# Buffer counts for the layer-norm scratch pool and the transposed projection tile in the attention loop's side streams

A Trainium2 kernel in Tile, reviewed for correctness before it was run.

## The reference

~~~python
import numpy as np
import jax
import jax.numpy as jnp
def _softmax(x, axis=-1):
    return jax.nn.softmax(x, axis=axis)
def _gelu(x):
    return jax.nn.gelu(x, approximate=True)
def _silu(x):
    return jax.nn.silu(x)
def _sigmoid(x):
    return jax.nn.sigmoid(x)
def _layernorm(x, axis=-1, eps=1e-05):
    m = jnp.mean(x, axis=axis, keepdims=True)
    v = jnp.var(x, axis=axis, keepdims=True)
    return (x - m) / jnp.sqrt(v + eps)
def _scatter_add(tgt, idx, src, axis=0):
    return tgt.at[idx].add(src)
def _segment_sum(src, seg, n):
    return jax.ops.segment_sum(src, seg, n)
kernel_name = 'mk_xattn_seq_d1_seqx_r2_996935'
def setup_inputs(seed: int=0):
    np.random.seed(seed)
    _w = jnp.asarray
    def _rec_inputs():
        import jax
        import jax.numpy as jnp
        _rk = jax.random.key(seed)
        x = 7.22e-05 + 1 * jax.random.normal(jax.random.fold_in(_rk, 1), (1, 4096, 512), jnp.float32)
        _lenS = 4096 - jax.random.randint(jax.random.fold_in(_rk, 7), (1,), 0, max(1, 4096 // 4) + 1, jnp.int32)
        _lenS2 = 3202 - jax.random.randint(jax.random.fold_in(_rk, 8), (1,), 0, max(1, 3202 // 4) + 1, jnp.int32)
        _ctx_1024P = jax.random.normal(jax.random.fold_in(_rk, 11), (1, 16, 512), jnp.float32)
        _ctx_1024c = jax.random.dirichlet(jax.random.fold_in(_rk, 511), 0.3 * jnp.ones((16,), jnp.float32), (1, 3202))
        _ctx_1024t = jnp.einsum('bsk,bkd->bsd', _ctx_1024c, _ctx_1024P)
        _ctx_1024t = _ctx_1024t * jax.lax.rsqrt(jnp.mean(jnp.square(_ctx_1024t)) + 1e-12) * 0.953939
        ctx_1024 = 4.13588e-05 + 0.999923 * (_ctx_1024t + 0.3 * jax.random.normal(jax.random.fold_in(_rk, 611), (1, 3202, 512), jnp.float32))
        itok_BxS2_4_31999 = jax.random.randint(jax.random.fold_in(_rk, 12), (1, 3202), 4, 16000, jnp.int32)
        _ctxb_2048x64P = jax.random.normal(jax.random.fold_in(_rk, 13), (1, 16, 64), jnp.float32)
        _ctxb_2048x64c = jax.random.dirichlet(jax.random.fold_in(_rk, 513), 0.3 * jnp.ones((16,), jnp.float32), (1, 3202))
        _ctxb_2048x64t = jnp.einsum('bsk,bkd->bsd', _ctxb_2048x64c, _ctxb_2048x64P)
        _ctxb_2048x64t = _ctxb_2048x64t * jax.lax.rsqrt(jnp.mean(jnp.square(_ctxb_2048x64t)) + 1e-12) * 0.953939
        ctxb_2048x64 = 0.50053 + 0.288505 * (_ctxb_2048x64t + 0.3 * jax.random.normal(jax.random.fold_in(_rk, 613), (1, 3202, 64), jnp.float32))
        return (x, ctx_1024, itok_BxS2_4_31999, ctxb_2048x64)
    x, ctx_1024, itok_BxS2_4_31999, ctxb_2048x64 = _rec_inputs()
    def _L0_xattn_setup():
        import jax, jax.numpy as jnp
        import numpy as np
        BATCH, T, H, S, P, NH = (4, 1024, 512, 64, 64, 8)
        HD = H // NH
        def _layernorm(x, g, b):
            mu = jnp.mean(x, axis=-1, keepdims=True)
            var = jnp.mean((x - mu) ** 2, axis=-1, keepdims=True)
            return (x - mu) * jax.lax.rsqrt(var + 1e-05) * g + b
        def _mha(q_in, kv_in, W_qkv, b_qkv, W_o, b_o):
            Wq, Wk, Wv = jnp.split(W_qkv, 3, axis=0)
            bq, bk, bv = jnp.split(b_qkv, 3, axis=0)
            def heads(x, W, b):
                y = x @ W.T + b
                return y.reshape(y.shape[0], y.shape[1], NH, HD).transpose(0, 2, 1, 3)
            q, k, v = (heads(q_in, Wq, bq), heads(kv_in, Wk, bk), heads(kv_in, Wv, bv))
            scores = jnp.einsum('bhqd,bhkd->bhqk', q, k) * (1.0 / np.sqrt(HD))
            attn = jax.nn.softmax(scores, axis=-1)
            out = jnp.einsum('bhqk,bhkd->bhqd', attn, v)
            out = out.transpose(0, 2, 1, 3).reshape(q_in.shape)
            return out @ W_o.T + b_o
        key = jax.random.key(seed)
        ks = jax.random.split(key, 16)
        sH = 1.0 / np.sqrt(H)
        d = {}
        d['builder_state'] = jax.random.normal(ks[0], (BATCH, T, H), jnp.float32)
        d['base_state'] = jax.random.normal(ks[1], (BATCH, T, H), jnp.float32)
        d['input_ids'] = jax.random.randint(ks[2], (BATCH, T), 0, 16000)
        d['program_probs'] = jax.random.uniform(ks[3], (BATCH, T, P), jnp.float32)
        d['A'] = jax.random.normal(ks[4], (S, S), jnp.float32) * (0.5 / np.sqrt(S))
        d['Bmat'] = jax.random.normal(ks[5], (H, S), jnp.float32) * sH
        d['Cmat'] = jax.random.normal(ks[6], (S, H), jnp.float32) * (1.0 / np.sqrt(S))
        d['W_in'] = jax.random.normal(ks[7], (H, H), jnp.float32) * sH
        d['b_in'] = jnp.zeros((H,), jnp.float32)
        d['W_qkv'] = jax.random.normal(ks[8], (3 * H, H), jnp.float32) * sH
        d['b_qkv'] = jnp.zeros((3 * H,), jnp.float32)
        d['W_o'] = jax.random.normal(ks[9], (H, H), jnp.float32) * sH
        d['b_o'] = jnp.zeros((H,), jnp.float32)
        d['W_prog'] = jax.random.normal(ks[10], (H, P), jnp.float32) * (1.0 / np.sqrt(P))
        d['b_prog'] = jnp.zeros((H,), jnp.float32)
        d['g1'] = jnp.ones((H,), jnp.float32)
        d['beta1'] = jnp.zeros((H,), jnp.float32)
        d['g2'] = jnp.ones((H,), jnp.float32)
        d['beta2'] = jnp.zeros((H,), jnp.float32)
        return d
    _L0_xattn_all = _L0_xattn_setup()
    _L0_xattn_in = {k: v for k, v in _L0_xattn_all.items() if k in ('A', 'Bmat', 'Cmat', 'W_in', 'b_in', 'W_qkv', 'b_qkv', 'W_o', 'b_o', 'W_prog', 'b_prog', 'g1', 'beta1', 'g2', 'beta2')}
    del _L0_xattn_all
    return {'x': x, 'ctx_1024': ctx_1024, 'itok_BxS2_4_31999': itok_BxS2_4_31999, 'ctxb_2048x64': ctxb_2048x64, 'L0_xattn_A': _L0_xattn_in['A'], 'L0_xattn_Bmat': _L0_xattn_in['Bmat'], 'L0_xattn_Cmat': _L0_xattn_in['Cmat'], 'L0_xattn_W_in': _L0_xattn_in['W_in'], 'L0_xattn_b_in': _L0_xattn_in['b_in'], 'L0_xattn_W_qkv': _L0_xattn_in['W_qkv'], 'L0_xattn_b_qkv': _L0_xattn_in['b_qkv'], 'L0_xattn_W_o': _L0_xattn_in['W_o'], 'L0_xattn_b_o': _L0_xattn_in['b_o'], 'L0_xattn_W_prog': _L0_xattn_in['W_prog'], 'L0_xattn_b_prog': _L0_xattn_in['b_prog'], 'L0_xattn_g1': _L0_xattn_in['g1'], 'L0_xattn_beta1': _L0_xattn_in['beta1'], 'L0_xattn_g2': _L0_xattn_in['g2'], 'L0_xattn_beta2': _L0_xattn_in['beta2']}
def reference(x, ctx_1024, itok_BxS2_4_31999, ctxb_2048x64, L0_xattn_A, L0_xattn_Bmat, L0_xattn_Cmat, L0_xattn_W_in, L0_xattn_b_in, L0_xattn_W_qkv, L0_xattn_b_qkv, L0_xattn_W_o, L0_xattn_b_o, L0_xattn_W_prog, L0_xattn_b_prog, L0_xattn_g1, L0_xattn_beta1, L0_xattn_g2, L0_xattn_beta2):
    import jax
    import jax.numpy as jnp
    def _L0_xattn_ref(builder_state, base_state, input_ids, program_probs, A, Bmat, Cmat, W_in, b_in, W_qkv, b_qkv, W_o, b_o, W_prog, b_prog, g1, beta1, g2, beta2):
        import jax, jax.numpy as jnp
        import numpy as np
        BATCH, T, H, S, P, NH = (4, 1024, 512, 64, 64, 8)
        HD = H // NH
        def _layernorm(x, g, b):
            mu = jnp.mean(x, axis=-1, keepdims=True)
            var = jnp.mean((x - mu) ** 2, axis=-1, keepdims=True)
            return (x - mu) * jax.lax.rsqrt(var + 1e-05) * g + b
        def _mha(q_in, kv_in, W_qkv, b_qkv, W_o, b_o):
            Wq, Wk, Wv = jnp.split(W_qkv, 3, axis=0)
            bq, bk, bv = jnp.split(b_qkv, 3, axis=0)
            def heads(x, W, b):
                y = x @ W.T + b
                return y.reshape(y.shape[0], y.shape[1], NH, HD).transpose(0, 2, 1, 3)
            q, k, v = (heads(q_in, Wq, bq), heads(kv_in, Wk, bk), heads(kv_in, Wv, bv))
            scores = jnp.einsum('bhqd,bhkd->bhqk', q, k) * (1.0 / np.sqrt(HD))
            attn = jax.nn.softmax(scores, axis=-1)
            out = jnp.einsum('bhqk,bhkd->bhqd', attn, v)
            out = out.transpose(0, 2, 1, 3).reshape(q_in.shape)
            return out @ W_o.T + b_o
        residual = builder_state
        x = _layernorm(builder_state, g1, beta1)
        base_n = _layernorm(base_state, g1, beta1)
        x = residual + _mha(x, base_n, W_qkv, b_qkv, W_o, b_o)
        residual = x
        xn = _layernorm(x, g2, beta2)
        U = (xn @ W_in.T + b_in) @ Bmat
        def step(s, u_t):
            s = jax.nn.silu(s @ A.T) + u_t
            return (s, s)
        _, states = jax.lax.scan(step, jnp.zeros((builder_state.shape[0], S), U.dtype), U.transpose(1, 0, 2))
        ssm_out = jnp.einsum('tbs,sh->bth', states, Cmat)
        x = residual + ssm_out
        mod = program_probs.mean(axis=1) @ W_prog.T + b_prog
        return x + mod[:, None, :]
    x = _L0_xattn_ref(x, ctx_1024, itok_BxS2_4_31999, ctxb_2048x64, L0_xattn_A, L0_xattn_Bmat, L0_xattn_Cmat, L0_xattn_W_in, L0_xattn_b_in, L0_xattn_W_qkv, L0_xattn_b_qkv, L0_xattn_W_o, L0_xattn_b_o, L0_xattn_W_prog, L0_xattn_b_prog, L0_xattn_g1, L0_xattn_beta1, L0_xattn_g2, L0_xattn_beta2)
    return x
_drawn_inputs = setup_inputs
def setup_inputs(seed=0):
    import zlib
    import numpy as np
    out = dict(_drawn_inputs(seed))
    spreads = {'L0_xattn_b_in': (0.0, 0.1),
     'L0_xattn_b_qkv': (0.0, 0.1),
     'L0_xattn_b_o': (0.0, 0.1),
     'L0_xattn_b_prog': (0.0, 0.1),
     'L0_xattn_g1': (1.0, 0.2),
     'L0_xattn_beta1': (0.0, 0.1),
     'L0_xattn_g2': (1.0, 0.2),
     'L0_xattn_beta2': (0.0, 0.1)}
    factors = {}
    for name, (base, spread) in spreads.items():
        noise = np.random.default_rng([zlib.crc32(name.encode()), seed]).standard_normal(out[name].shape)
        drawn = base * np.exp(spread * noise) if base else spread * noise
        out[name] = jnp.asarray(drawn.astype(out[name].dtype))
    for name, factor in factors.items():
        out[name] = (out[name] * factor).astype(out[name].dtype)
    return out
~~~

## The kernel before

This version deadlocked:

~~~text
DeadlockException: Deadlock detected!
Tile xh_y384_4610 (needed by I-4612, InstActivation from kernel.py::113) is waiting for a slot of tag 'xh' of pool 'ln' (bufs=2); all of that tag's slots are held by xh_x2_1_4245, xh_y256_4411.
Tile v_1_2_0_4875 (needed by I-4876, InstDMACopy from kernel.py::642) is waiting for a slot of tag 'v' of pool 'kp' (bufs=13); all of that tag's slots are held by v_1_1_0_4240, v_1_1_10_4493, v_1_1_11_4513, v_1_1_12_4545, v_1_1_1_4265, v_1_1_2_4287, v_1_1_3_4313, v_1_1_4_4335, v_1_1_5_4363, v_1_1_6_4383, v_1_1_7_4405, v_1_1_8_4438, v_1_1_9_4461.
If the tiles on a line above must be live at the same time, raise bufs= for their tag or give some of them another tag.
  line 895, in kernel: with _tile.TileContext(nc) as tc:
~~~

~~~python
from contextlib import ExitStack
import concourse.bass as bass
import concourse.tile as tile
from concourse import mybir
from concourse.masks import make_identity
from concourse._compat import with_exitstack
F32 = mybir.dt.float32
BF16 = mybir.dt.bfloat16
I32 = mybir.dt.int32
AF = mybir.ActivationFunctionType
ALU = mybir.AluOpType
AX = mybir.AxisListType
PSUM = bass.MemoryType.PSUM
DRAM = bass.MemoryType.DRAM
T, S2, H, NH, HD, NS = 4096, 3202, 512, 8, 64, 64
P = 128
NC = H // P
NCH = 26
CK = 124
NDC = NCH // 2
GC = 4
QB = 512
NQB = T // QB
NT = QB // P
QU = QB // 2
LAG = 3
EPS = 1e-5
L = 16
WARM = 8
NCK = T // L // 2
TOL = 2.0**-21
def keys(c):
    return CK if c < GC else CK - 1
def key0(c):
    return c * (CK - 1) + min(c, GC)
@with_exitstack
def xattn_ssm_kernel(
    ctx: ExitStack,
    tc: tile.TileContext,
    x: bass.AP,
    ctx_in: bass.AP,
    ctxb: bass.AP,
    at: bass.AP,
    bmat: bass.AP,
    cmat: bass.AP,
    w_in: bass.AP,
    b_in: bass.AP,
    wqkv_t: bass.AP,
    b_qkv: bass.AP,
    wo_t: bass.AP,
    b_o: bass.AP,
    wprog_t: bass.AP,
    b_prog: bass.AP,
    g1: bass.AP,
    beta1: bass.AP,
    g2: bass.AP,
    beta2: bass.AP,
    out: bass.AP,
):
    nc = tc.nc
    dram = ctx.enter_context(tc.tile_pool(name="dram", bufs=1, space=DRAM))
    x1d = dram.tile([T, H], F32, name="x1d")
    kd = dram.tile([NC, NDC, P, 2 * CK], F32, name="kd")
    vd = dram.tile([NC, NDC, CK, 2, P], F32, name="vd")
    const = ctx.enter_context(tc.tile_pool(name="const", bufs=1))
    u = const.tile([P, L, NCK], F32, name="u")
    ident = const.tile([P, P], F32, name="ident")
    make_identity(nc, ident)
    ones = const.tile([P, HD], F32, name="ones")
    nc.vector.memset(ones, 1.0)
    neg_half = const.tile([P, 1], F32, name="neg_half")
    nc.gpsimd.memset(neg_half, -0.5)
    g1s = const.tile([P, NC], F32, name="g1s")
    be1s = const.tile([P, NC], F32, name="be1s")
    g2s = const.tile([P, NC], F32, name="g2s")
    be2s = const.tile([P, NC], F32, name="be2s")
    bqkv = const.tile([P, 3 * NC], F32, name="bqkv")
    wc = const.tile([P, NC, NS], F32, name="wc")
    bu = const.tile([P, 1], F32, name="bu")
    rowb = const.tile([P, H], F32, name="rowb")
    modb = const.tile([P, H], F32, name="modb")
    a_t = const.tile([P, P], F32, name="a_t")
    nc.vector.memset(a_t, 0.0)
    actx = ctx.enter_context(ExitStack())
    kv = actx.enter_context(tc.tile_pool(name="kv", bufs=1))
    wq = kv.tile([P, NC, H], F32, name="wq")
    wo = kv.tile([P, NC, H], F32, name="wo")
    ln = actx.enter_context(tc.tile_pool(name="ln", bufs=2))
    def normalize(xt, n, name, later=False, pool=None):
        pool = pool or ln
        st = pool.tile([P, nc.vector.BN_STATS_DIM], F32, tag="st", name=f"st_{name}")
        nc.vector.bn_stats(st[:n], xt[:n])
        mv = pool.tile([P, nc.vector.BN_AGGR_DIM], F32, tag="mv", name=f"mv_{name}")
        nc.vector.bn_aggr(mv[:n], st[:n])
        ve = pool.tile([P, 1], F32, tag="ve", name=f"ve_{name}")
        nc.gpsimd.tensor_scalar(ve[:n], mv[:n, 1:2], EPS, None, ALU.add)
        rstd = pool.tile([P, 1], F32, tag="rstd", name=f"rstd_{name}")
        nc.gpsimd.tensor_tensor(rstd[:n], ve[:n], neg_half[:n], ALU.pow)
        nmr = pool.tile([P, 1], F32, tag="nmr", name=f"nmr_{name}")
        nc.gpsimd.tensor_scalar(
            nmr[:n], mv[:n, 0:1], rstd[:n], -1.0, ALU.mult, ALU.mult
        )
        def scaled():
            xh = pool.tile([P, H], F32, tag="xh", name=f"xh_{name}")
            nc.scalar.activation(
                xh[:n], xt[:n], AF.Identity, bias=nmr[:n], scale=rstd[:n]
            )
            return xh
        return scaled if later else scaled()
    def normalized(xt, name, got):
        xh = ln.tile([P, H], F32, tag="xh", name=f"xh_{name}")
        total = ln.tile([P, 1], F32, tag="total", name=f"total_{name}")
        nc.scalar.activation(xh, xt, AF.Identity, accum_out=total)
        yield "head"
        mean = ln.tile([P, 1], F32, tag="mean", name=f"mean_{name}")
        nc.gpsimd.tensor_scalar(mean, total, -1.0 / H, None, ALU.mult)
        yield "head"
        yield "head"
        square = ln.tile([P, 1], F32, tag="square", name=f"square_{name}")
        nc.scalar.activation(xh, xt, AF.Square, bias=mean, accum_out=square)
        yield "head"
        ve = ln.tile([P, 1], F32, tag="ve", name=f"ve_{name}")
        nc.gpsimd.tensor_scalar(ve, square, 1.0 / H, EPS, ALU.mult, ALU.add)
        rstd = ln.tile([P, 1], F32, tag="rstd", name=f"rstd_{name}")
        nc.gpsimd.tensor_tensor(rstd, ve, neg_half, ALU.pow)
        nmr = ln.tile([P, 1], F32, tag="nmr", name=f"nmr_{name}")
        nc.gpsimd.tensor_tensor(nmr, mean, rstd, ALU.mult)
        yield "head"
        yield "head"
        nc.scalar.activation(xh, xt, AF.Identity, bias=nmr, scale=rstd)
        got.append(xh)
    def transposes(pool, tag, xh, n, name):
        tp = pool.tile([P, NC, P], F32, tag=tag, name=f"tp_{name}")
        for c in range(NC):
            nc.tensor.transpose(
                tp[:, c, :n], xh[:n, c * P : (c + 1) * P], ident[:n, :n]
            )
        return tp[:, :, :n]
    xp_ = actx.enter_context(tc.tile_pool(name="xp", bufs=2))
    xnp = actx.enter_context(tc.tile_pool(name="xnp", bufs=1))
    qp = actx.enter_context(tc.tile_pool(name="qp", bufs=6))
    ps_m = actx.enter_context(tc.tile_pool(name="ps_m", bufs=1, space=PSUM))
    ps_f = actx.enter_context(tc.tile_pool(name="ps_f", bufs=1, space=PSUM))
    turns = [ps_m, ps_f]
    def bank(name, shape=(P, 512)):
        turns.reverse()
        return turns[0].tile(list(shape), F32, tag="m", name=name)
    qt = {}
    def queries(Q, fetched=None):
        xn = xnp.tile([P, NC, QB], F32, tag="xn", name=f"xn_{Q}")
        def load(t):
            r = Q * QB + t * P
            xt = xp_.tile([P, H], F32, tag="x", name=f"x_{r}", bufs=3)
            nc.sync.dma_start(xt, x[r : r + P, :])
            return xt
        for t in range(NT):
            name = f"x{Q}_{t}"
            if fetched:
                xh = normalize(fetched[:, t, :], P, name)
                yield "pe"
                tp = transposes(turns[t % 2], "m", xh, P, name)
            else:
                xt, got = load(t), []
                yield "head"
                yield "head"
                yield from normalized(xt, name, got)
                yield "pe"
                tp = transposes(ps_m, "m", got[0], P, name)
            yield "head"
            nc.scalar.copy(xn[:, :, t * P : (t + 1) * P], tp)
        for hp in range(NC):
            name = f"pq_{Q}_{hp}"
            yield "pe"
            pq = bank(name) if fetched else ps_m.tile([P, 512], F32, tag="m", name=name)
            for i in range(NC):
                nc.tensor.matmul(
                    pq,
                    wq[:, i, hp * P : (hp + 1) * P],
                    xn[:, i, :],
                    start=(i == 0),
                    stop=(i == NC - 1),
                )
                if i < NC - 1 and not fetched:
                    yield "pe"
            yield "head"
            t = qp.tile([P, QB], F32, tag="q", name=f"q_{Q}_{hp}")
            nc.scalar.activation(
                t, pq, AF.Identity, bias=bias[:, hp : hp + 1], scale=HD**-0.5
            )
            qt[Q, hp] = t
    prep = ExitStack()
    kps = prep.enter_context(tc.tile_pool(name="kps", bufs=2, space=PSUM))
    wp = prep.enter_context(tc.tile_pool(name="wkv", bufs=1))
    cin = prep.enter_context(tc.tile_pool(name="cin", bufs=3))
    ctp = prep.enter_context(tc.tile_pool(name="cT", bufs=2))
    wsrc = wqkv_t.rearrange("(c p) o -> p c o", p=P)
    bias = const.tile([P, 3 * NC], F32, name="bias")
    wk = wp.tile([P, NC, H], F32, name="wk")
    wv = wp.tile([P, NC, H], F32, name="wv")
    raw = [wp.tile([P, NC, H], F32, name=f"raw_{k}") for k in "qkv"]
    def fetch_w(k, queue, part=slice(0, NC)):
        queue.dma_start(raw[k][:, part], wsrc[:, part, k * H : (k + 1) * H])
    def gain(k, w):
        for i in range(NC):
            nc.vector.tensor_scalar(
                w[:, i, :], raw[k][:, i, :], g1s[:, i : i + 1], None, ALU.mult
            )
    def shift(k):
        pr = bank(f"pr_{k}")
        for i in range(NC):
            nc.tensor.matmul(
                pr[0:1, :], be1s[:, i : i + 1], raw[k][:, i, :],
                start=(i == 0), stop=(i == NC - 1),
            )
        yield
        row = wp.tile([1, H], F32, name=f"shift_{k}")
        nc.vector.tensor_copy(row, pr[0:1, :])
        yield
        pb = bank(f"pb_{k}")
        for o in range(NC):
            nc.tensor.matmul(
                pb[:, o : o + 1], row[:, o * P : (o + 1) * P], ones[0:1, 0:1],
                start=True, stop=True,
            )
        yield
        nc.vector.tensor_tensor(
            bias[:, k * NC : (k + 1) * NC],
            pb[:, :NC],
            bqkv[:, k * NC : (k + 1) * NC],
            ALU.add,
        )
        yield
    def side():
        fetch_w(0, nc.scalar)
        yield from shift(2)
        win = wp.tile([P, NC, H], F32, name="win")
        nc.scalar.dma_start(win, w_in.rearrange("(c p) i -> p c i", p=P))
        bm = wp.tile([P, NC, NS], F32, name="bm")
        nc.scalar.dma_start(bm, bmat.rearrange("(c p) s -> p c s", p=P))
        bi = wp.tile([P, NC], F32, name="bi")
        nc.scalar.dma_start(bi, b_in)
        gain(0, wq)
        yield from shift(0)
        cb = wp.tile([P, S2 // P, NS], F32, name="cb")
        a = S2 // P * P
        nc.scalar.dma_start(cb, ctxb[:a, :].rearrange("(p c) d -> p c d", p=P))
        cb2 = wp.tile([S2 - a, NS], F32, name="cb2")
        nc.scalar.dma_start(cb2, ctxb[a:, :])
        x0 = wp.tile([P, NT, H], F32, name="x0")
        yield
        nc.vector.tensor_scalar(bias[:, :NC], bias[:, :NC], HD**-0.5, None, ALU.mult)
        nc.scalar.dma_start(rowb, b_o.rearrange("(a h) -> a h", a=1).to_broadcast([P, H]))
        nc.scalar.dma_start(modb, b_prog.to_broadcast([P, H]))
        wp_t = wp.tile([NS, H], F32, name="wp_t")
        nc.scalar.dma_start(wp_t, wprog_t)
        for k in (0, NS):
            nc.scalar.dma_start(a_t[k : k + NS, k : k + NS], at)
        yield
        nc.scalar.dma_start(wo, wo_t.rearrange("(c p) o -> p c o", p=P))
        pw = bank("pw")
        for c in range(NC):
            nc.tensor.matmul(
                pw[:NS, :], bm[:, c, :], win[:, c, :], start=(c == 0), stop=(c == NC - 1)
            )
        yield
        wct = wp.tile([NS, H], F32, name="wct")
        nc.vector.tensor_copy(wct, pw[:NS, :])
        yield
        pt = bank("pt", (P, NC, P))
        for i in range(NC):
            nc.tensor.transpose(
                pt[:, i, :NS], wct[:, i * P : (i + 1) * P], ident[:NS, :NS]
            )
        yield
        wcr = wp.tile([P, NC, NS], F32, name="wcr")
        nc.vector.tensor_copy(wcr, pt[:, :, :NS])
        for i in range(NC):
            nc.vector.tensor_scalar(
                wc[:, i, :], wcr[:, i, :], g2s[:, i : i + 1], None, ALU.mult
            )
        yield
        pb = bank("pb")
        for c in range(NC):
            nc.tensor.matmul(
                pb[:NS, 0:1], bm[:, c, :], bi[:, c : c + 1], start=(c == 0), stop=False
            )
        for i in range(NC):
            nc.tensor.matmul(
                pb[:NS, 0:1], wcr[:, i, :], be2s[:, i : i + 1], start=False, stop=(i == NC - 1)
            )
        yield
        for k in (0, NS):
            nc.vector.tensor_copy(bu[k : k + NS], pb[:NS, 0:1])
        sums = wp.tile([P, NS], F32, name="sums")
        nc.vector.tensor_reduce(sums, cb.rearrange("p c d -> p d c"), AX.X, ALU.add)
        nc.scalar.dma_start(x0, x[:QB, :].rearrange("(t p) h -> p t h", p=P))
        yield
        pm = bank("pm")
        for i, t in enumerate((sums, cb2)):
            n = t.shape[0]
            nc.tensor.matmul(
                pm[:NS, 0:1], t, ones[:n, 0:1], start=(i == 0), stop=(i == 1)
            )
        yield
        mean = wp.tile([NS, 1], F32, name="mean")
        nc.vector.tensor_scalar(mean, pm[:NS, 0:1], 1.0 / S2, None, ALU.mult)
        yield
        for dst, terms in (
            (modb, [(mean, wp_t)]),
            (rowb, [(bias[:, 2 * NC + c : 2 * NC + c + 1], wo[:, c, :]) for c in range(NC)]),
        ):
            pr = bank("pr")
            for i, (left, right) in enumerate(terms):
                nc.tensor.matmul(
                    pr, left.to_broadcast([left.shape[0], P]), right,
                    start=(i == 0), stop=(i == len(terms) - 1),
                )
            yield
            nc.vector.tensor_tensor(dst, pr, dst, ALU.add)
            yield
        yield from queries(0, x0)
    cxs, xhs, cts = {}, {}, {}
    def load_chunk(c):
        if c < NCH:
            n = keys(c)
            xt = cin.tile([CK, H], F32, tag="cx", name=f"cx_{c}", bufs=8)
            nc.sync.dma_start(xt[:n], ctx_in[key0(c) : key0(c) + n, :])
            cxs[c] = xt
    def norm_chunk(c):
        if c < NCH:
            xhs[c] = normalize(cxs.pop(c), keys(c), f"c{c}", pool=cin)
    def turn_chunk(c):
        if c < NCH:
            g, n = c // GC, keys(c)
            if c % GC == 0:
                cts[g] = ctp.tile([P, NC, GC * CK], F32, tag="ct", name=f"ct_{g}")
            o = key0(c) - key0(g * GC)
            copy = nc.vector.tensor_copy if c % 2 else nc.scalar.copy
            copy(cts[g][:, :, o : o + n], transposes(kps, "t", xhs.pop(c), n, f"c{c}"))
    with tc.manual_schedule():
        load_chunk(0)
        nc.scalar.dma_start(g1s, g1)
        fetch_w(2, nc.scalar, slice(0, NC // 2))
        fetch_w(2, nc.sync, slice(NC // 2, NC))
        load_chunk(1)
        load_chunk(2)
        fetch_w(1, nc.scalar)
        load_chunk(3)
        for t, src in ((be1s, beta1), (bqkv, b_qkv), (g2s, g2), (be2s, beta2)):
            nc.sync.dma_start(t, src)
        for c in range(4, 7):
            load_chunk(c)
        norm_chunk(0)
        turn_chunk(0)
        gain(2, wv)
        norm_chunk(1)
        turn_chunk(1)
        norm_chunk(2)
        work = side()
        first = shift(1)
        for c in range(NCH):
            load_chunk(c + 7)
            norm_chunk(c + 3)
            g, n = c // GC, keys(c)
            ct, o = cts[g], key0(c) - key0(g * GC)
            pv = kps.tile([P, 512], F32, tag="v", name=f"pv_{c}")
            for i in range(NC):
                nc.tensor.matmul(
                    pv[:n, :H],
                    ct[:, i, o : o + n],
                    wv[:, i, :],
                    start=(i == 0),
                    stop=(i == NC - 1),
                )
            turn_chunk(c + 2)
            vs = cin.tile([CK, NC, P], F32, tag="vs", name=f"vs_{c}")
            nc.scalar.copy(vs[:n], pv[:n, :H])
            nc.sync.dma_start(
                vd[:, c // 2, :n, c % 2, :].rearrange("h p d -> p h d"), vs[:n]
            )
            if c < GC:
                if c == 1:
                    gain(1, wk)
                for _ in range((0, 1, 1, 2)[c]):
                    next(first)
            else:
                next(work, None)
            if c % GC < GC - 1 and c < NCH - 1:
                continue
            n_g = o + n
            for hp in range(NC):
                pk = kps.tile([P, 512], F32, tag="k", name=f"pk_{g}_{hp}")
                for i in range(NC):
                    nc.tensor.matmul(
                        pk[:, :n_g],
                        wk[:, i, hp * P : (hp + 1) * P],
                        ct[:, i, :n_g],
                        start=(i == 0),
                        stop=(i == NC - 1),
                    )
                ks = cin.tile([P, GC * CK], F32, tag="ks", name=f"ks_{g}_{hp}")
                nc.scalar.activation(
                    ks[:, :n_g], pk[:, :n_g], AF.Identity, bias=bias[:, NC + hp : NC + hp + 1]
                )
                for b in range(g * GC, c + 1, 2):
                    m, k = 2 * keys(b), key0(b) - key0(g * GC)
                    nc.sync.dma_start(kd[hp, b // 2, :, :m], ks[:, k : k + m])
                for _ in range(2 if g > 1 else 1):
                    next(work, None)
        left = sum(1 for _ in work)
        assert left == 0, left
    prep.close()
    lctx = ExitStack()
    ps_s = lctx.enter_context(tc.tile_pool(name="ps_s", bufs=2, space=PSUM))
    ps_b = lctx.enter_context(tc.tile_pool(name="ps_b", bufs=1, space=PSUM))
    ps_o = lctx.enter_context(tc.tile_pool(name="ps_o", bufs=1, space=PSUM))
    accp = actx.enter_context(tc.tile_pool(name="accp", bufs=2))
    op = actx.enter_context(tc.tile_pool(name="op", bufs=6))
    small = actx.enter_context(tc.tile_pool(name="small", bufs=2))
    kp = lctx.enter_context(tc.tile_pool(name="kp", bufs=NDC))
    sp_ = lctx.enter_context(tc.tile_pool(name="sp_", bufs=NDC + LAG + 5))
    o_t = {}
    def scores(w, c):
        n, q = keys(2 * c), w["q"]
        s = ps_s.tile([P, 2, 2, QU], F32, tag="s", name=f"s_{w['name']}_{c}")
        for b in range(2):
            for a in range(2):
                r = slice(a * HD, (a + 1) * HD)
                nc.tensor.matmul(
                    s[:n, a, b, :],
                    kts[(*w["at"][:2], c)][r, b * n : (b + 1) * n],
                    q[r],
                    start=True,
                    stop=True,
                )
        t = sp_.tile([CK, 2, 2, QU], F32, tag="s", name=f"p_{w['name']}_{c}")
        w["s"][c] = t
        w["ps"] = s
        nc.scalar.copy(t[:n], s[:n])
    def running(w, c):
        n, s = keys(2 * c), w["ps"]
        if c == 0:
            w["top"] = w["s"][0]
            return
        before = w["top"]
        if c == 1:
            w["top"] = accp.tile([CK, 2, 2, QU], F32, tag="top", name=f"top_{w['name']}")
        nc.vector.tensor_tensor(w["top"][:n], s[:n], before[:n], ALU.max)
    def maximum(w):
        m = small.tile([P, 2, 2], F32, tag="m", name=f"m_{w['name']}")
        for t in range(2):
            tp = ps_f.tile([P, 2, 2, CK], F32, tag="m", name=f"tt_{w['name']}_{t}")
            for a in range(2):
                for b in range(2):
                    nc.tensor.transpose(
                        tp[:, a, b, :],
                        w["top"][:, a, b, t * P : (t + 1) * P],
                        ident[:CK, :CK],
                    )
            yield
            nc.vector.tensor_reduce(
                m[:, t, :], tp.rearrange("p a b k -> p a (b k)"), AX.X, ALU.max
            )
            yield
        mb = ps_b.tile([P, 2, QU], F32, tag="b", name=f"mb_{w['name']}")
        w["mb"] = mb
        for t in range(2):
            for a in range(2):
                nc.tensor.transpose(
                    mb[:CK, a, t * P : (t + 1) * P],
                    m[:, t, a : a + 1].to_broadcast([P, CK]),
                    ident,
                )
        yield
    def subtract(w, c):
        n, t = keys(2 * c), w["s"][c]
        nc.vector.tensor_tensor(
            t[:n],
            t[:n],
            w["mb"][:n].unsqueeze(2).to_broadcast([n, 2, 2, QU]),
            ALU.subtract,
        )
    def weights(w, c):
        n, t = keys(2 * c), w["s"][c]
        nc.scalar.activation(t[:n], t[:n], AF.Exp)
        if w["last"] and c in PE_SUMS:
            return
        before = w.get("acc")
        if before is None:
            w["acc"] = t
            return
        if c == 1:
            w["acc"] = accp.tile([CK, 2, 2, QU], F32, tag="acc", name=f"acc_{w['name']}")
        nc.gpsimd.tensor_tensor(w["acc"][:n], t[:n], before[:n], ALU.add)
    def product(w, c):
        n, t = keys(2 * c), w["s"].pop(c)
        if c == 0:
            w["po"] = ps_o.tile([P, 2, QU], F32, tag="o", name=f"po_{w['name']}")
        for b in range(2):
            for a in range(2):
                nc.tensor.matmul(
                    w["po"][a * HD : (a + 1) * HD, 0, :],
                    vts[(*w["at"][:2], c)][:n, b, a * HD : (a + 1) * HD],
                    t[:n, a, b, :],
                    start=(c == 0 and b == 0),
                    stop=(c == NDC - 1 and b == 1),
                )
        if w["last"] and c in PE_SUMS:
            if c == PE_SUMS[0]:
                w["pd"] = ps_m.tile([P, 512], F32, tag="m", name=f"pd_{w['name']}")
            sums(w["pd"], t, n, c == PE_SUMS[0], False)
    def sums(pd, t, n, start, stop):
        for b in range(2):
            for a in range(2):
                nc.tensor.matmul(
                    pd[a * HD : (a + 1) * HD, :QU],
                    ones[:n],
                    t[:n, a, b, :],
                    start=(start and b == 0),
                    stop=(stop and b == 1),
                )
    def finish_last(w):
        Q, hp, half = w["at"]
        o = o_t[Q, hp][:, half * QU : (half + 1) * QU]
        nc.scalar.copy(o, w["po"][:, 0, :])
        sums(w["pd"], w["acc"], CK, False, True)
        rd = op.tile([P, QU], F32, tag="rd", name="rd_last", bufs=1)
        for t in range(2):
            nc.vector.reciprocal(
                rd[:, t * P : (t + 1) * P], w["pd"][:, t * P : (t + 1) * P]
            )
        nc.vector.tensor_tensor(o, o, rd, ALU.mult)
    def finish(w):
        name, acc = w["name"], w["acc"]
        Q, hp, half = w["at"]
        if half == 0:
            o_t[Q, hp] = op.tile([P, QB], F32, tag="o", name=f"o_{Q}_{hp}")
        o = o_t[Q, hp][:, half * QU : (half + 1) * QU]
        nc.scalar.copy(o, w["po"][:, 0, :])
        both = accp.tile([CK, 2, QU], F32, tag="both", name=f"both_{name}", bufs=1)
        nc.gpsimd.tensor_tensor(both, acc[:, :, 0, :], acc[:, :, 1, :], ALU.add)
        yield "head"
        yield "head"
        yield "head"
        yield "pe"
        pd = ps_f.tile([P, 2, 2, CK], F32, tag="m", name=f"pd_{name}")
        for t in range(2):
            for a in range(2):
                nc.tensor.transpose(
                    pd[:, t, a, :], both[:, a, t * P : (t + 1) * P], ident[:CK, :CK]
                )
        yield "head"
        rd = small.tile([P, 2, 2], F32, tag="rd", name=f"rd_{name}")
        wide = op.tile([P, 2, 2, HD], F32, tag="rd", name=f"wide_{name}", bufs=1)
        junk = wide.rearrange("p t a d -> p (t a d)")[:, :CK]
        for t in range(2):
            for a in range(2):
                nc.scalar.activation(
                    junk, pd[:, t, a, :], AF.Identity, accum_out=rd[:, t, a : a + 1]
                )
        yield "head"
        nc.vector.reciprocal(rd, rd)
        nc.scalar.copy(wide, rd.unsqueeze(3).to_broadcast([P, 2, 2, HD]))
        yield "head"
        yield "pe"
        rb = ps_f.tile([P, 512], F32, tag="m", name=f"rb_{name}")
        for t in range(2):
            nc.tensor.transpose(
                rb[:, t * P : (t + 1) * P],
                wide[:, t].rearrange("p a d -> p (a d)"),
                ident,
            )
        yield "head"
        nc.vector.tensor_tensor(o, o, rb[:, :QU], ALU.mult)
    def project(Q, tiles, pools=None):
        xp, n_x, n_t, ps = pools or (xp_, 3, 1, ps_m)
        for t in tiles:
            r = Q * QB + t * P
            xt = xp.tile([P, H], F32, tag="x", name=f"xr_{r}", bufs=n_x)
            nc.sync.dma_start(xt, x[r : r + P, :])
            yield "head"
            nc.gpsimd.tensor_tensor(xt, xt, rowb, ALU.add)
            yield "pe"
            pa = ps.tile([P, H], F32, tag="m", name=f"pa_{r}")
            for c in range(NC):
                nc.tensor.matmul(
                    pa,
                    o_t[Q, c][:, t * P : (t + 1) * P],
                    wo[:, c, :],
                    start=(c == 0),
                    stop=(c == NC - 1),
                )
                if c < NC - 1:
                    yield "pe"
            yield "head"
            x1 = xp.tile([P, H], F32, tag="x1", name=f"x1_{r}")
            nc.vector.tensor_tensor(x1, pa, xt, ALU.add)
            if pools:
                scaled = normalize(x1, P, f"y{r}", later=True)
                nc.gpsimd.tensor_tensor(xt, x1, modb, ALU.add)
                yield "head"
                got = [scaled()]
                nc.sync.dma_start(x1d[r : r + P, :], xt)
            else:
                got = []
                yield "head"
                nc.sync.dma_start(x1d[r : r + P, :], x1)
                yield from normalized(x1, f"y{r}", got)
            yield "pe"
            tp = transposes(ps, "m", got[0], P, f"y{r}")
            yield "head"
            xn = xp.tile([P, NC, P], F32, tag="xn2", name=f"xn2_{r}", bufs=n_t)
            nc.scalar.copy(xn, tp)
            yield "pe"
            half, c0 = divmod(r // L, NCK)
            hs = slice(half * NS, (half + 1) * NS)
            pu = ps.tile([P, P], F32, tag="m", name=f"pu_{r}")
            for c in range(NC):
                nc.tensor.matmul(
                    pu[hs], wc[:, c, :], xn[:, c, :], start=(c == 0), stop=(c == NC - 1)
                )
            yield "head"
            nc.scalar.activation(
                u[hs, :, c0 : c0 + P // L].rearrange("s j c -> s c j"),
                pu[hs].rearrange("s (c j) -> s c j", j=L),
                AF.Identity,
                bias=bu[hs],
            )
    kts, vts = {}, {}
    def load_k(i, c):
        Q, hp, half = units[i]
        if half == 0:
            t = kp.tile([P, 2 * CK], F32, tag="k", name=f"k_{Q}_{hp}_{c}")
            n = 2 * keys(2 * c)
            nc.sync.dma_start(t[:, :n], kd[hp, c, :, :n])
            kts[Q, hp, c] = t
    def load_v(i, c):
        Q, hp, half = units[i]
        if half == 0:
            t = kp.tile([CK, 2, P], F32, tag="v", name=f"v_{Q}_{hp}_{c}")
            n = keys(2 * c)
            nc.sync.dma_start(t[:n], vd[hp, c, :n])
            vts[Q, hp, c] = t
    units = [(Q, hp, half) for Q in range(NQB) for hp in range(NC) for half in range(2)]
    steps = [(i, c) for i in range(len(units)) for c in range(NDC)]
    AHEAD = 4
    PE_SUMS = range(2, NDC, 2)
    ws = {}
    beside = {"finish": [], "a": [], "b": [], "queries": []}
    waits, owner = {}, []
    def at(k):
        if 0 <= k < len(steps):
            return ws[steps[k][0]], steps[k][1]
    def advance(k, what):
        if not beside[k] or waits.get(k, "head") != what:
            return False
        waits[k] = next(beside[k][0], None)
        if waits[k] is None:
            beside[k].pop(0)
            waits.pop(k)
        return True
    def heads():
        for k in beside:
            if advance(k, "head") and owner == [k]:
                owner.clear()
    def tail():
        if advance("finish", "pe"):
            return
        for k in owner or ("a", "b", "queries"):
            if advance(k, "pe"):
                owner[:] = [k]
                break
    with tc.manual_schedule():
        for g in range(AHEAD):
            load_k(*steps[g])
        for g in range(len(steps) + NDC + LAG + 2):
            b = g - NDC - LAG
            if g + AHEAD < len(steps):
                load_k(*steps[g + AHEAD])
            if 0 <= b + AHEAD < len(steps):
                load_v(*steps[b + AHEAD])
            if g < len(steps):
                i, c = steps[g]
                Q, hp, half = units[i]
                if c == 0:
                    ws[i] = dict(
                        name=f"{Q}_{hp}_{half}", at=units[i], s={}, last=i == len(units) - 1,
                        q=qt[Q, hp][:, half * QU : (half + 1) * QU],
                    )
                    if (hp, half) == (1, 0) and Q + 1 < NQB:
                        beside["queries"].append(queries(Q + 1))
            now, prev, sub, exp, mul = at(g), at(g - 1), at(b), at(b - 1), at(b - 2)
            ends = {k: at(g - k)[0] for k in (1, 2, 3) if at(g - k) and at(g - k)[1] == NDC - 1}
            if 3 in ends and sub:
                subtract(*sub)
            if prev:
                running(*prev)
            for k in (2, 3):
                if k in ends:
                    next(ends[k]["max"])
            if exp:
                weights(*exp)
            heads()
            if now:
                scores(*now)
            if 3 not in ends and sub:
                subtract(*sub)
            if mul:
                w, c = mul
                for k in (c - 1, c) if c % 2 else (c,) if c == NDC - 1 else ():
                    product(w, k)
                if mul[0]["last"] and mul[1] == NDC - 1:
                    finish_last(mul[0])
                elif mul[1] == NDC - 1:
                    beside["finish"].append(finish(mul[0]))
                    waits["finish"] = "head"
                    advance("finish", "head")
                    if mul[0]["at"][1:] == (NC - 1, 1):
                        for k in range(2):
                            beside["ab"[k]].append(project(mul[0]["at"][0], range(k, NT, 2)))
            for k in (1, 2, 3):
                if k in ends:
                    w = ends[k]
                    if k == 1:
                        w["max"] = maximum(w)
                    next(w["max"])
            if not ends:
                tail()
        assert not any(beside.values()), beside
    lctx.close()
    tp_ = ctx.enter_context(tc.tile_pool(name="tp_", bufs=1))
    x1r = x1d.rearrange("(v c j) o -> v j c o", v=2, j=L)
    outr = out.rearrange("(v c j) o -> v j c o", v=2, j=L)
    done = (NQB - 1) * QB // L - NCK
    rows = {}
    def fetch(v, j, c0, c1, name):
        if (v, j) not in rows or c0 == 0:
            rows[v, j] = tp_.tile([P, H], F32, tag="row", name=f"row_{name}_{v}_{j}", bufs=2 * L)
        t = rows[v, j][c0:c1]
        nc.sync.dma_start(t, x1r[v, j, c0:c1])
        if c0 == 0:
            nc.gpsimd.tensor_tensor(t, t, modb[:c1], ALU.add)
    lastx = ExitStack()
    ps_t = lastx.enter_context(tc.tile_pool(name="ps_t", bufs=5, space=PSUM))
    tails = [project(NQB - 1, (t,), (tp_, NT, NT, ps_t)) for t in range(NT)]
    for g in tails:
        next(g)
    for j in range(L):
        fetch(0, j, 0, NCK, "c")
        fetch(1, j, 0, done, "c")
    while tails:
        for g in list(tails):
            if next(g, None) is None:
                tails.remove(g)
    lastx.close()
    for j in range(L):
        fetch(1, j, done, NCK, "c")
    sp = tp_
    c2 = sp.tile([P, H], F32, name="c2")
    for k in (0, NS):
        nc.scalar.dma_start(c2[k : k + NS], cmat)
    a_half = sp.tile([P, P], F32, name="a_half")
    nc.vector.tensor_scalar(a_half, a_t, 0.5, None, ALU.mult)
    thp = ctx.enter_context(tc.tile_pool(name="thp", bufs=2))
    ps_z = ctx.enter_context(tc.tile_pool(name="ps_z", bufs=3, space=PSUM))
    ps_y = ctx.enter_context(tc.tile_pool(name="ps_y", bufs=3, space=PSUM))
    us = sp.tile([P, NCK], F32, name="us")
    nc.vector.memset(us[:, 0:1], 0.0)
    nc.vector.tensor_copy(us[:, 1:], u[:, L - 1, : NCK - 1])
    nc.vector.tensor_copy(us[NS:, 0:1], u[:NS, L - 1, NCK - 1 :])
    he = [sp.tile([P, NCK], F32, name=f"he{i}") for i in range(2)]
    h = sp.tile([P, L, NCK], F32, name="h")
    ok = sp.tile([P, NCK], F32, name="ok")
    def move(dst, t):
        nc.vector.tensor_copy(dst[:, 1:], t[:, : NCK - 1])
        nc.vector.tensor_copy(dst[NS:, 0:1], t[:NS, NCK - 1 :])
    def sweep(first, start, name, each=None):
        banks = {}
        for j in range(first, L):
            q = j // 4
            if q not in banks:
                z = ps_z.tile([P, 4, NCK], F32, tag="z", name=f"z_{name}_{q}")
                if q:
                    nc.tensor.matmul(
                        z, a_t, u[:, 4 * q - 1 : 4 * q + 3, :], start=True, stop=True
                    )
                else:
                    nc.tensor.matmul(z[:, 0, :], a_t, us, start=True, stop=True)
                    nc.tensor.matmul(
                        z[:, 1:, :], a_t, u[:, :3, :], start=False, stop=True,
                        skip_group_check=True,
                    )
                banks[q] = z
            zj = banks[q][:, j % 4, :]
            before = h[:, j - 1, :] if j > first else start
            if before is not None:
                nc.tensor.matmul(
                    zj, a_half, before, start=False, stop=True, skip_group_check=True
                )
            th = thp.tile([P, NCK], F32, tag="th", name=f"th_{name}_{j}")
            nc.scalar.activation(th, zj, AF.Tanh, scale=0.5)
            nc.vector.scalar_tensor_tensor(h[:, j, :], th, 1.0, zj, ALU.add, ALU.mult)
            if each is not None:
                each(j)
    def output(j, name):
        s = thp.tile([P, NCK], F32, tag="st", name=f"st_{name}_{j}")
        nc.vector.scalar_tensor_tensor(s, h[:, j, :], 0.5, u[:, j, :], ALU.mult, ALU.add)
        pys = []
        for v in range(2):
            r = slice(v * NS, (v + 1) * NS)
            py = ps_y.tile([P, H], F32, tag="y", name=f"py_{name}_{j}_{v}")
            pys.append(py)
            nc.tensor.matmul(py, s[r], c2[r], start=True, stop=True)
        for v, py in enumerate(pys):
            y = rows[v, j]
            nc.vector.tensor_tensor(y, py, y, ALU.add)
            nc.scalar.dma_start(outr[v, j], y)
    for t in he:
        nc.vector.memset(t[:, 0:1], 0.0)
    sweep(L - WARM, None, "a")
    move(he[0], h[:, L - 1, :])
    sweep(0, he[0], "b")
    move(he[1], h[:, L - 1, :])
    sweep(0, he[1], "c", each=lambda j: output(j, "c"))
    top = sp.tile([P, 1], F32, name="top")
    nc.vector.tensor_reduce(
        top, h[:, L - 1, :], AX.X, ALU.max, apply_absolute_value=True
    )
    nc.vector.tensor_scalar(top, top, TOL, None, ALU.mult)
    df = sp.tile([P, NCK], F32, name="df")
    move(he[0], h[:, L - 1, :])
    nc.vector.tensor_tensor(df, he[0], he[1], ALU.subtract)
    nc.vector.tensor_scalar(ok, df, top, None, ALU.is_le)
    nc.vector.tensor_scalar(df, df, -1.0, None, ALU.mult)
    nc.vector.tensor_scalar(df, df, top, None, ALU.is_le)
    nc.vector.tensor_tensor(ok, ok, df, ALU.mult)
    bad = sp.tile([P, 1], F32, name="bad")
    nc.vector.tensor_reduce(bad, ok, AX.X, ALU.add, negate=True)
    nc.vector.tensor_scalar(bad, bad, float(NCK), None, ALU.add)
    pbad = ps_y.tile([P, H], F32, tag="y", name="pbad")
    nc.tensor.matmul(pbad[0:1, 0:1], bad, ones[:, 0:1], start=True, stop=True)
    nbad = sp.tile([1, 1], I32, name="nbad")
    nc.vector.tensor_copy(nbad, pbad[0:1, 0:1])
    n = nc.values_load(nbad[0:1, 0:1], min_val=0, max_val=P * NCK)
    with tc.If(n > 0):
        with tc.For_i(0, 2 * NCK, 1):
            sweep(0, he[0], "r")
            move(he[0], h[:, L - 1, :])
        for j in range(L):
            for v in range(2):
                fetch(v, j, 0, NCK if v == 0 else done, "r")
            fetch(1, j, done, NCK, "r")
            output(j, "r")
def _columns(a):
    return a.reshape(-1, P).T
_L = "L0_xattn_"
_INS = [
    ("x", lambda a: a[0]),
    ("ctx_1024", lambda a: a[0]),
    ("ctxb_2048x64", lambda a: a[0]),
    (_L + "A", lambda a: a.T),
    (_L + "Bmat", None),
    (_L + "Cmat", None),
    (_L + "W_in", None),
    (_L + "b_in", _columns),
    (_L + "W_qkv", lambda a: a.T),
    (_L + "b_qkv", _columns),
    (_L + "W_o", lambda a: a.T),
    (_L + "b_o", None),
    (_L + "W_prog", lambda a: a.T),
    (_L + "b_prog", lambda a: a.reshape(1, -1)),
    (_L + "g1", _columns),
    (_L + "beta1", _columns),
    (_L + "g2", _columns),
    (_L + "beta2", _columns),
]
def kernel(**inputs):
    import numpy as _np
    import concourse.bacc as _bacc
    import concourse.tile as _tile
    from concourse import mybir as _mybir
    from concourse.bass_utils import run_bass_kernel_spmd as _run
    nc = _bacc.Bacc("TRN2", target_bir_lowering=False, num_devices=1)
    arrays, args = {}, []
    for name, lay in _INS:
        a = _np.asarray(inputs[name])
        a = _np.ascontiguousarray(lay(a) if lay else a)
        arrays[f"in_{name}_dram"] = a
        args.append(
            nc.dram_tensor(
                f"in_{name}_dram", a.shape, _mybir.dt.from_np(a.dtype), kind="ExternalInput"
            ).ap()
        )
    args.append(nc.dram_tensor("out_dram", (T, H), F32, kind="ExternalOutput").ap())
    with _tile.TileContext(nc) as tc:
        xattn_ssm_kernel(tc, *args)
    r = _run(nc, [arrays], core_ids=[0])
    return r.results[0]["out_dram"].reshape(1, T, H)
~~~

## The change

Three side streams run beside the attention loop: two projection streams, "a" and "b", and the query projection for the next block. Each normalizes on ScalarE through scratch tiles from the shared `ln` pool, and the earlier version stopped because three streams competed for two `xh` slots. The change gives `ln` three buffers, one per stream. It also gives `xn2` two buffers, so that both projection streams can hold a transposed tile at once.

~~~diff
--- before.py
+++ after.py
@@ -84,9 +84,9 @@
     actx = ctx.enter_context(ExitStack())
     kv = actx.enter_context(tc.tile_pool(name="kv", bufs=1))
     wq = kv.tile([P, NC, H], F32, name="wq")
     wo = kv.tile([P, NC, H], F32, name="wo")
-    ln = actx.enter_context(tc.tile_pool(name="ln", bufs=2))
+    ln = actx.enter_context(tc.tile_pool(name="ln", bufs=3))
     def normalize(xt, n, name, later=False, pool=None):
         pool = pool or ln
         st = pool.tile([P, nc.vector.BN_STATS_DIM], F32, tag="st", name=f"st_{name}")
         nc.vector.bn_stats(st[:n], xt[:n])
@@ -572,9 +572,9 @@
             )
         yield "head"
         nc.vector.tensor_tensor(o, o, rb[:, :QU], ALU.mult)
     def project(Q, tiles, pools=None):
-        xp, n_x, n_t, ps = pools or (xp_, 3, 1, ps_m)
+        xp, n_x, n_t, ps = pools or (xp_, 3, 2, ps_m)
         for t in tiles:
             r = Q * QB + t * P
             xt = xp.tile([P, H], F32, tag="x", name=f"xr_{r}", bufs=n_x)
             nc.sync.dma_start(xt, x[r : r + P, :])
~~~

## The check

The check is the build for the chip, then a run in the instruction-level simulator with its race detector on. The run must end, and the outputs must be finite and agree with the reference within bounds. The ways it can end:

A. it passes
B. a data race: two accesses to the same memory (SBUF, PSUM or DRAM) that nothing orders, a PSUM bank conflict among them
C. a semaphore race: a wait that different increments can meet, or an increment or clear that is not ordered with a wait and can change what the wait sees
D. deadlock or hang: instructions wait on each other for ever, whether the build finds the cycle, the simulator stops, or the run times out
E. NaN or inf turns up in an output or on the way
F. wrong values: finite, but they differ from the reference by more than the check allows
G. a read of memory that was never written or still holds another tile's data, or an access out of bounds
H. the build refuses the kernel: no space, an operand or instruction that the hardware rules do not allow, or a check of the builder such as low-precision accumulation
I. the chip stops the program with an error

## The review, before the run

**Slots, the reason for the change.**
- Each side stream runs sequentially, so it holds at most one `xh`, `total`, `mean`, `square`, `ve`, `rstd` and `nmr`. Streams a, b and queries need three of each, and `bufs=3` covers that.
- `xn2` needs two slots. After b's copy at a "head", `owner` clears and `tail()` prefers a. Stream a can then transpose and copy its own `xn2` before b's `pu` matmuls read b's.
- `x` has 3 slots for three streams, and `x1` has 2 for a and b.
- `o` has 6 slots. The seventh live tile appears near step 83 of the next block. The old report places b's second normalization before about step 64, so the projection has read its `o_t` tiles by then.
- `sp_` has 21 slots against about 20 live tiles: a lag of 18 plus the pairing in `product`.

**PSUM.**
- `ps_m` has one bank. `owner` is set at a "pe" and cleared only when that stream's "head" has emitted the reader, so no other stream allocates the bank in between.
- `ps_f` is shared by `finish` and `maximum`. `tail()` is skipped when `ends` is non-empty, and the reads of `pd` and `rb` come at the next `heads()`, before the next `tt`.
- Banks in the loop: 1 + 1 + 4 + 1 + 1 = 8. In preparation: 6 + 2 = 8. Both fit and are unchanged.

**Tails.** Four lockstep `project` generators use `normalize(..., later=True)` with three `rstd` and `nmr` slots and one `x1`. This part is outside `manual_schedule`, so an earlier tail's `scaled()` can move ahead and free slots.

**Query timing.** A query tile takes about 9 steps and four take about 36. Starting at step 26 of 104, this leaves slack before `qt[Q, hp]` is looked up.

**Numerics.** Unchanged: mean, then centred squares, then `pow` with -0.5.

**SBUF space, per partition.** The change costs 2048 B for `xh`, 256 B for eight small tags at 32 B each, and 2048 B for `xn2`: 4352 B in all. The attention loop is the peak, and `const`, `kv`, `ln`, `xp`, `xnp` and `qp` all stay open there:

| Pool | Bytes |
|---|---|
| const | 14912 |
| kv (`wq`, `wo`) | 16384 |
| ln (3 × 2304) | 6912 |
| xp (3 + 2 + 2 tiles of 2048) | 14336 |
| xnp | 8192 |
| qp (6 × 2048) | 12288 |
| accp (`top` 2 × 4096, `acc` 2 × 4096, `both` 2048) | 18432 |
| op (6 × 2048 + 1024) | 13312 |
| small | 128 |
| kp (13 × (992 + 1024)) | 26208 |
| sp_ (21 × 4096) | 86016 |
| **Total** | **217120** |

The Trainium skill's "SBUF — State Buffer" page gives 224 KiB per partition, less a 16 KiB descriptor scratch. That leaves about 208 KiB, or 212992 B. The new total is over by 4128 B.

The earlier version comes to 212768 B, which fits with 224 B to spare. That agrees with its having reached slot scheduling. The single-buffered `both`, `wide` and `xn` also suggest a layout already packed to the limit.

Nothing is released to compensate. `prep.close()` happens before this phase, and `actx` stays open to the end. The preparation phase (about 200608 B) and the tail phase (about 204320 B) still fit, so only the loop overflows.

**Least trusted place.** `sp_ = lctx.enter_context(tc.tile_pool(name="sp_", bufs=NDC + LAG + 5))`, the last and largest pool opened for the attention loop on top of the enlarged ones. Dropping one `sp_` buffer would still leave the total about 32 B over. The remaining doubt is the exact usable limit; if it is larger, the slot fix looks sound.

Chances: A 14%, B 1%, C 1%, D 5%, E 0%, F 2%, G 1%, H 75%, I 1%.

Forecast: H

## The result

The version was refused by the build.

~~~text
ValueError: Not enough space for pool "sp_" with 84 kb per partition, max_allocated=0 in MemoryType.SB. There was 79.8125 kb per partition left
  Pool allocated at kernel.py:421
  line 896, in kernel: xattn_ssm_kernel(tc, *args)
~~~

## The repair

A later version passed the same check. Against the failing version:

~~~diff
--- before.py
+++ after.py
@@ -428,7 +428,7 @@
                 r = slice(a * HD, (a + 1) * HD)
                 nc.tensor.matmul(
                     s[:n, a, b, :],
-                    kts[(*w["at"][:2], c)][r, b * n : (b + 1) * n],
+                    kts[w["i"], c][r, b * n : (b + 1) * n],
                     q[r],
                     start=True,
                     stop=True,
@@ -500,7 +500,7 @@
             for a in range(2):
                 nc.tensor.matmul(
                     w["po"][a * HD : (a + 1) * HD, 0, :],
-                    vts[(*w["at"][:2], c)][:n, b, a * HD : (a + 1) * HD],
+                    vts[w["i"], c][:n, b, a * HD : (a + 1) * HD],
                     t[:n, a, b, :],
                     start=(c == 0 and b == 0),
                     stop=(c == NDC - 1 and b == 1),
@@ -628,19 +628,15 @@
             )
     kts, vts = {}, {}
     def load_k(i, c):
-        Q, hp, half = units[i]
-        if half == 0:
-            t = kp.tile([P, 2 * CK], F32, tag="k", name=f"k_{Q}_{hp}_{c}")
-            n = 2 * keys(2 * c)
-            nc.sync.dma_start(t[:, :n], kd[hp, c, :, :n])
-            kts[Q, hp, c] = t
+        t = kp.tile([P, 2 * CK], F32, tag="k", name=f"k_{i}_{c}", bufs=AHEAD + 2)
+        n = 2 * keys(2 * c)
+        nc.sync.dma_start(t[:, :n], kd[units[i][1], c, :, :n])
+        kts[i, c] = t
     def load_v(i, c):
-        Q, hp, half = units[i]
-        if half == 0:
-            t = kp.tile([CK, 2, P], F32, tag="v", name=f"v_{Q}_{hp}_{c}")
-            n = keys(2 * c)
-            nc.sync.dma_start(t[:n], vd[hp, c, :n])
-            vts[Q, hp, c] = t
+        t = kp.tile([CK, 2, P], F32, tag="v", name=f"v_{i}_{c}", bufs=AHEAD + 5)
+        n = keys(2 * c)
+        nc.sync.dma_start(t[:n], vd[units[i][1], c, :n])
+        vts[i, c] = t
     units = [(Q, hp, half) for Q in range(NQB) for hp in range(NC) for half in range(2)]
     steps = [(i, c) for i in range(len(units)) for c in range(NDC)]
     AHEAD = 4
@@ -684,7 +680,7 @@
                 Q, hp, half = units[i]
                 if c == 0:
                     ws[i] = dict(
-                        name=f"{Q}_{hp}_{half}", at=units[i], s={}, last=i == len(units) - 1,
+                        i=i, name=f"{Q}_{hp}_{half}", at=units[i], s={}, last=i == len(units) - 1,
                         q=qt[Q, hp][:, half * QU : (half + 1) * QU],
                     )
                     if (hp, half) == (1, 0) and Q + 1 < NQB:
~~~

## Which parts matter

Each of these was run through the same check:

- only the part of the repair at lines 687 to 687 (from `name=f"{Q}_{hp}_{half}", at=units[i], s={}, last=i == len(units) - 1,`) of the failing version: was refused by the build, as before

## Why

**The fault.** The change adds SBUF in two places: `ln = actx.enter_context(tc.tile_pool(name="ln", bufs=3))` and the `n_t` of 2 in `pools or (xp_, 3, 2, ps_m)`. Nothing else shrinks, and the attention loop already filled the partition almost completely.

The cost per partition is as follows.
- The third `ln` buffer adds one `xh` of 512 floats, 2048 B. It also adds one slot for each of eight small tags (`st`, `mv`, `ve`, `rstd`, `nmr`, `total`, `mean`, `square`), at 32 B each, 256 B.
- The second `xn2` buffer is `[P, NC, P]` in F32, 2048 B.
- Together they come to 4352 B.

**The message.** `sp_` is opened last of the loop's pools, with `bufs=NDC + LAG + 5`, which is 13 + 3 + 5 = 21. Each tile is 2 × 2 × 256 floats, 4096 B, so the pool needs 86016 B, the 84 kb of the message. The tool reports 79.8125 kb left, which is 81728 B, so the pool is 4288 B short.

Without the 4352 B, 86080 B would have been left. The earlier version therefore had 64 B to spare. That fits its having got through allocation and stopped later, over slots. `sp_` is named only because it comes last; its own size did not change.

The traceback points at the call `xattn_ssm_kernel(tc, *args)`. The earlier deadlock was reported at the `with` line of the context. This run therefore ended before slots were scheduled, and by itself says nothing about whether the deadlock was gone.

**The repair.** It takes the space from `kp`. Before, a K or V tile was loaded only when `half == 0` and served both query halves for a head pair. All 13 chunks had to stay resident: 13 × (992 + 1024) = 26208 B.

Afterwards `load_k` and `load_v` load a tile for every unit, so a tile lives only from its prefetch to its use.
- For K, steps g to g + 4 are live, five tiles; `bufs=AHEAD + 2` gives six.
- For V, `product` lags the loop's `b` by two steps, or by three for the first chunk of a pair. Steps b − 3 to b + 4 are live, eight tiles; `bufs=AHEAD + 5` gives nine.

`kp` then needs 6 × 992 + 9 × 1024 = 15168 B, which is 11040 B less. About 92768 B is left for `sp_`, some 6752 B more than it asks for. This cures the shortage. The price, read from the code, is that `kd` and `vd` are read twice as often; no timing is shown.

The new keys `kts[w["i"], c]` and `vts[w["i"], c]`, and the `i=i` entry, free no memory. They let each half find its own tile and are needed for consistency. The run of the `i=i` line alone bears this out for that entry: the build still refused. The new lookup keys were not run alone. The loader changes were not run alone. With the old three-part lookup keys they would miss the new two-part keys.

The repair keeps `bufs=3` on `ln` and two `xn2` buffers, and that version passed. Those counts are therefore sufficient together with the new K and V loading.

**Not settled.** By the tool's figure, reverting only `ln` or only `xn2` would not recover 4288 B. Dropping one `sp_` buffer would still leave 192 B missing. Dropping two would fit, but whether 19 slots would schedule is open. None of these was run. Whether the two enlarged buffers alone cure the old deadlock with the old `kp` is not shown either.

## On a chip

No program is produced, so nothing reaches a chip. The limit comes from the chip's memory less a reserve. The Trainium skill's "SBUF — State Buffer" page gives 224 KiB of memory per partition with 16 KiB reserved for DMA descriptors. The loop's roughly 217120 B would fit only by reaching into that reserve; what that would do is not shown.

## The review in hindsight

The forecast was right. The step that decided it was adding up every pool open during the attention loop, after finding that "`const`, `kv`, `ln`, `xp`, `xnp` and `qp` all stay open there", and setting 217120 B against the usable size of about 208 KiB. It also named the `sp_` line, where the build stopped, as the least trusted place.

The shortage came out at 4128 B, where the tool implies 4288 B. The 160 B gap lies in the "about 208 KiB" limit or in a small allocation missing from the table or undercounted there; the message does not say which. So "fits with 224 B to spare" for the earlier version was really 64 B, and the "about 32 B over" after dropping one `sp_` buffer would be 192 B. Neither conclusion changes. The review flagged the exact limit as its remaining doubt.

## What to carry to other kernels

When a deadlock over slots is answered by raising `bufs=`, multiply out the bytes: a pool-wide `bufs` grows every tag of the pool that has no count of its own. Add up all pools open at the same time at the fullest phase, and compare with the usable partition size rather than the raw one. The pool named in the refusal may merely be the last one opened. Space can come from another pool whose tiles stay resident for reuse: here reloading K and V for each unit cut 13 buffers to 6 and 9.
